# A change to a kernel

A Trainium2 kernel in Tile. Each change is traced through the code before it is run; then its result is given, and at the end why.

## The inputs

From the reference program:

~~~python
kernel_name = 'mk_seq_postln_d4_jaxref_r8_66d21c'
~~~

The reference program's inputs, by name, type and shape:

~~~text
L0_attn_tokens: float32 [8, 256, 128]
L0_attn_norm_w: float32 [128]
L0_attn_a: float32 [16, 64, 64]
L0_attn_b: float32 [16, 8, 64]
L0_attn_c: float32 [16, 64, 8]
L0_attn_skip: float32 [16, 8]
L0_attn_w_out: float32 [128, 128]
L0_attn_b_out: float32 [128]
L0_ffn_router_w: float32 [8, 128]
L0_ffn_w1: float32 [8, 128, 256]
L0_ffn_w2: float32 [8, 256, 128]
L1_attn_latent_queries: float32 [1, 64, 16, 8]
L1_attn_W_k: float32 [128, 128]
L1_attn_W_v: float32 [128, 128]
L1_attn_W_g: float32 [1024, 128]
L1_attn_W_p: float32 [128, 128]
L1_ffn_gate_w: float32 [64, 128]
L1_ffn_gate_bias: float32 [64]
L1_ffn_eg_w: float32 [64, 64, 128]
L1_ffn_eu_w: float32 [64, 64, 128]
L1_ffn_ed_w: float32 [64, 128, 64]
L1_ffn_sg_w: float32 [128, 128]
L1_ffn_su_w: float32 [128, 128]
L1_ffn_sd_w: float32 [128, 128]
L2_attn_Wq: float32 [128, 128]
L2_attn_Wk: float32 [128, 128]
L2_attn_Wv: float32 [128, 256]
L2_attn_Wg: float32 [128, 256]
L2_attn_Wgk: float32 [128, 4]
L2_attn_bgk: float32 [4]
L2_attn_Wo: float32 [256, 128]
L2_attn_gnorm_w: float32 [64]
L2_ffn_router_w: float32 [160, 128]
L2_ffn_expert_bias: float32 [160]
L2_ffn_w_gate: float32 [160, 64, 128]
L2_ffn_w_down: float32 [160, 128, 64]
L2_ffn_w_gate_shared: float32 [64, 128]
L2_ffn_w_down_shared: float32 [128, 64]
L3_attn_ln1_w: float32 [6, 128]
L3_attn_ln1_b: float32 [6, 128]
L3_attn_wq: float32 [6, 128, 128]
L3_attn_wk: float32 [6, 128, 128]
L3_attn_wv: float32 [6, 128, 128]
L3_attn_wo: float32 [6, 128, 128]
L3_attn_bo: float32 [6, 128]
L3_attn_ln2_w: float32 [6, 128]
L3_attn_ln2_b: float32 [6, 128]
L3_attn_w1: float32 [6, 128, 512]
L3_attn_w2: float32 [6, 512, 128]
L3_ffn_router_prob: float32 [4, 256, 4]
L3_ffn_norm_w: float32 [128]
L3_ffn_norm_b: float32 [128]
L3_ffn_q_w: float32 [128, 128]
L3_ffn_q_b: float32 [128]
L3_ffn_k_w: float32 [128, 128]
L3_ffn_k_b: float32 [128]
L3_ffn_v_w: float32 [128, 128]
L3_ffn_v_b: float32 [128]
L3_ffn_o_w: float32 [128, 128]
L3_ffn_o_b: float32 [128]
~~~

## The kernel

This version passes the check below. Parts that the changes do not touch are left out, as marked.

~~~python
from contextlib import ExitStack
import numpy as np
import concourse.bass as bass
import concourse.tile as tile
from concourse import mybir
from concourse.masks import make_identity
from concourse._compat import with_exitstack
F32 = mybir.dt.float32
I32 = mybir.dt.int32
U32 = mybir.dt.uint32
AF = mybir.ActivationFunctionType
ALU = mybir.AluOpType
AX = mybir.AxisListType
P = 128
B, T, D = 8, 256, 128
NT = B * T
NG = 4
GT = NT // NG
HT = NT // 2
TILE, BLOCK = 64, 8
EXPERTS, TOP = 160, 8
NEG = -1.0e30
class Lane:
    def __init__(self, tc, ctx, i):
        self.i = i
        self.small = ctx.enter_context(tc.tile_pool(name=f"small{i}", bufs=3))
        self.ps = ctx.enter_context(tc.tile_pool(name=f"ps_{i}", bufs=2, space=bass.MemoryType.PSUM))
        self.work = None
@with_exitstack
def tile_post_ln_blocks(ctx: ExitStack, tc: tile.TileContext, I, out: bass.AP):
    nc = tc.nc
    V, S, G, PE = nc.vector, nc.scalar, nc.gpsimd, nc.tensor
    const = ctx.enter_context(tc.tile_pool(name="const", bufs=1))
    lanes = [Lane(tc, ctx, i) for i in range(2)]
    norms = [ctx.enter_context(tc.tile_pool(name=f"norm{g}", bufs=2)) for g in range(NG)]
    xs = [ctx.enter_context(tc.tile_pool(name=f"xs{g}", bufs=2)) for g in range(NG)]
    dram = ctx.enter_context(tc.tile_pool(name="dram", bufs=1, space=bass.MemoryType.DRAM))
    def bank(pool):
        return pool.tile([P, 512], F32, tag=pool.name, name=pool.name)
    def quarters(t):
        return t.rearrange("p (a b) -> p a b", b=P)
    def load(pool, key, tag=None):
        ap = I[key]
        t = pool.tile(list(ap.shape), F32, tag=tag or key, name=tag or key)
        nc.sync.dma_start(out=t, in_=ap)
        return t
    def load_row(pool, key):
        n = I[key].shape[1]
        t = pool.tile([P, n], F32, tag=key, name=key)
        nc.sync.dma_start(out=t, in_=I[key].partition_broadcast(P))
        return t
    ident = const.tile([P, P], F32, tag="ident", name="ident")
    make_identity(nc, ident)
    magic = const.tile([P, 16], U32, tag="magic", name="magic")
    V.memset(magic, 0x5F3759E0)
    ones = const.tile([P, 160], F32, tag="ones", name="ones")
    V.memset(ones, 1.0)
    def bc_last(ap, n):
        return ap.unsqueeze(len(ap.shape)).to_broadcast(list(ap.shape) + [n])
    def inv_sqrt(pool, var, n, eps, scale=1.0):
        def t(tag, dt=F32):
            return pool.tile([P, n], dt, tag=f"{tag}{n}", name=tag)
# ... lines 63 to 76 left out
    def normalize(g, dst, src, eps=1e-5):
        st = norms[g].tile([P, 4, 6], F32, tag="bn_st", name="bn_st")
        mv = norms[g].tile([P, 4, 2], F32, tag="bn_mv", name="bn_mv")
# ... lines 80 to 83 left out
        off = norms[g].tile([P, 2], F32, tag="bn_off", name="bn_off")
# ... lines 85 to 93 left out
    def transpose4(src, pool):
        ps = quarters(bank(pool))
        for j in range(4):
            PE.transpose(ps[:, j, :], src[:, j, :], ident)
        return ps
    x, xT = [None] * NG, [None] * NG
    acc = [None] * NG
    def tokens(g, src):
        t = xs[g].tile([P, 4, D], F32, tag="x", name="x")
        normalize(g, t, src)
        return t
    def transposed(ln, g, src):
        t = xtp[g].tile([P, GT], F32, tag="xT", name="xT")
        S.copy(quarters(t), transpose4(src, ln.ps))
        return t
    def mixed(ln, g, src):
        x[g] = tokens(g, src)
        xT[g] = transposed(ln, g, x[g])
    def close(ln, g):
        y = xs[g].tile([P, GT], F32, tag="x", name="y")
        V.tensor_tensor(y, acc[g], xT[g], ALU.add)
        x[g] = tokens(g, transpose4(quarters(y), ln.ps))
        xT[g] = transposed(ln, g, x[g])
    def l0_attn(x):
        TB = 16
        cols = [slice(32 * c, 32 * c + 32) for c in range(4)]
        sides = [slice(0, 64), slice(64, 128)]
        with ExitStack() as es:
            wp = es.enter_context(tc.tile_pool(name="l0w", bufs=1))
            wk = es.enter_context(tc.tile_pool(name="l0k", bufs=2))
# ... lines 124 to 132 left out
            xnT = wp.tile([P, T // 2, 2, B], F32, tag="xnT", name="xnT")
            xd = wp.tile([P, T // 2, 2, 2, B], F32, tag="xd", name="xd")
            outsT = wp.tile([P, B, T], F32, tag="outsT", name="outsT")
            states = []
            for h in range(2):
                states.append([])
                for k in range(2):
                    t = wp.tile([P, TB * 4 * 32 + 8], F32, tag=f"st{h}{k}", name=f"st{h}{k}")
                    (V if h else G).memset(t, 0.0)
                    states[h].append(t)
            for g in range(NG):
                sq = wk.tile([P, 4, D], F32, tag="sq", name="sq")
                G.tensor_tensor(out=sq, in0=x[g], in1=x[g], op=ALU.mult)
                ms = lanes[g % 2].small.tile([P, 4], F32, tag="ms", name="ms")
                V.tensor_reduce(ms, sq, AX.X, ALU.add)
                r = inv_sqrt(norms[g], ms, 4, 1e-4, 1.0 / D)
                xs = wk.tile([P, 4, D], F32, tag="xs", name="xs")
# ... lines 150 to 162 left out
            ps_m = es.enter_context(tc.tile_pool(name="ps_s", bufs=4, space=bass.MemoryType.PSUM))
            HB = TB // 2
            def inputs(n):
# ... lines 166 to 169 left out
                def product(u, h, s, c):
                    return PE.matmul(
                        us[h][sides[c], :, u, s, :, c, :],
                        lhsT=b_sb[:, u, 4 * h + 2 * s + c, :],
                        rhs=xd[:, n // 2 : (n + HB) // 2, u, :, :],
                        start=(u == 0 and s == 0),
                        stop=False,
                        skip_group_check=True,
                    )
# ... lines 179 to 182 left out
                return us, todo
            def outputs(blk):
                st = [states[h][blk % 2][:, : TB * 4 * 32] for h in range(2)]
                st = [t.rearrange("p (t u k e z b) -> p t u k e z b", t=TB // 2, u=2, k=4, e=2, z=2) for t in st]
# ... lines 187 to 190 left out
                def product(u, k, q):
                    return PE.matmul(
                        pm[cols[q], u],
                        lhsT=c_sb[:, u, 2 * q + k, :],
                        rhs=st[q // 2][:, :, u, 2 * (q % 2) + k, :, 1, :],
                        start=(u == 0 and k == 0),
                        stop=(u == 1 and k == 1),
                        skip_group_check=True,
                    )
                def finish():
                    for u in range(2):
                        o = outsT[:, :, blk * TB : (blk + 1) * TB].rearrange("p b (t u) -> p t u b", u=2)[:, :, u]
                        V.scalar_tensor_tensor(o, xnT[:, ts, u], skip, pm[:, u, :, 0], ALU.mult, ALU.add)
                        V.tensor_tensor(o, pm[:, u, :, 1], o, ALU.add)
# ... lines 205 to 211 left out
            def in_turn(m):
                nonlocal last
                if last is not None:
                    behind(m.ins, last, "steps in turn")
                last = m.ins
            outs, finish, ended = [], None, [[], []]
            prev = [states[h][1][:, (TB - 1) * 128 :] for h in range(2)]
            for n in range(T):
# ... lines 220 to 226 left out
                for h in range(2):
# ... lines 228 to 244 left out
                    if t == 0 and blk > 1:
                        tc.add_manual_dep(
# ... lines 247 to 266 left out
            for g in range(NG):
                xb = wk.tile([P, 4, D], F32, tag="sq", name="xb")
# ... lines 269 to 283 left out
    def experts(half, name, units, func, comb_d, rows, gated=False, shared=None, also=None):
# ... lines 285 to 288 left out
        def down(w, h, g, begin, end):
            PE.matmul(acc[g], lhsT=w, rhs=h, start=begin, stop=end, skip_group_check=True)
        def run(u, wg, wu, wd, bc, begin, end):
            for i, g in enumerate(half):
                pg = bank(ps_m)
                PE.matmul(pg, lhsT=wg, rhs=xT[g], start=True, stop=True)
                h = mp.tile([P, GT], F32, tag="h", name="h", bufs=4)
# ... lines 296 to 308 left out
        for u in range(units):
            c = u % chunk
            if c == 0:
                w = []
                for part in ("g", "u", "d") if gated else ("g", "d"):
                    t = mp.tile([P, chunk, P], F32, tag="w" + part, name="w" + part)
                    nc.sync.dma_start(out=t, in_=I[f"{name}_w{part}"][:, u : u + chunk, :])
                    w.append(t)
            if rows(u) != have:
                have = rows(u)
                bc = mp.tile([P, HT], F32, tag="bc", name="bc")
                n = P // len(have)
                for i, e in enumerate(have):
                    nc.sync.dma_start(
                        out=bc[i * n : (i + 1) * n, :], in_=comb_d[e : e + 1, :].partition_broadcast(n)
                    )
            run(
                u, w[0][:, c, :], w[1][:, c, :] if gated else None, w[-1][:, c, :], bc,
                u == 0, u == units - 1 and shared is None,
            )
        if shared is not None:
            run(units, *shared, None, False, True)
        while todo:
            down(*todo.pop(0))
    def l0_experts(half):
        experts(half, "F0", 16, AF.Gelu, comb0[half[0] // 2], lambda u: [u // 2], also=clear)
    def l1_experts(half):
        experts(half, "F1", 32, AF.Silu, comb1[half[0] // 2], lambda u: [2 * u, 2 * u + 1], True, shared1)
    def clear(h, u, i, after):
        n = places // (4 * P)
        at = u * 2 + i
        for b in range(at * n // 32, (at + 1) * n // 32):
            ld = nc.sync.dma_start(
                out=placed[h][b * 4 * P : (b + 1) * 4 * P, :].rearrange("(p c) d -> p c d", c=4),
                in_=zero.unsqueeze(1).to_broadcast([P, 4, D]),
            ).ins
            tc.add_manual_dep(
                ld, after.name, mybir.DependencyInfo(mybir.DependencyClass.Sync, mybir.DependencyReason.DATA),
                reason="behind the scan",
            )
    def to_dram(ln, g, comb_d, cg, n):
        ps = bank(ln.ps)
        for j in range(4):
            PE.transpose(ps[:n, j * P : (j + 1) * P], cg[:, j, :], ident)
        ct = ln.route.tile([P, GT], F32, tag="ct", name="ct")[:n]
        S.copy(ct, ps[:n])
        nc.sync.dma_start(out=comb_d[g // 2][:, (g % 2) * GT : (g % 2 + 1) * GT], in_=ct)
    own_blocks = EXPERTS // BLOCK
    blocks = own_blocks + HT * TOP // TILE // BLOCK
    places = blocks * BLOCK * TILE
    chosen, upto, count, weight = [None] * NG, [None] * NG, [None] * NG, [None] * NG
    row, share, placed_at = [None] * NG, [None] * NG, [None] * NG
    sums = [None] * NG
    placing = [[], []]
    rest = [None]
    piece_of = [None, None]
    def behind(ins, other, why):
        tc.add_manual_dep(
            ins, other.name, mybir.DependencyInfo(mybir.DependencyClass.NoSync, mybir.DependencyReason.DATA), reason=why
        )
    def pause(after):
        m = G.memset(idle, 0.0).ins
        behind(m, after, "a rest between transfers")
        rest[0] = m
    def ranks(ln, g, sel, cg, rk, part):
        n = EXPERTS
        chosen[g], weight[g] = sel, cg
        V.tensor_tensor(part[:, 0, :], sel[:, 0, :], sel[:, 1, :], ALU.add)
        for j in range(2):
            V.tensor_tensor(part[:, j + 1, :], part[:, j, :], sel[:, j + 2, :], ALU.add)
        for h in range(2):
            ps = bank(ln.ps)[:, : 2 * n].rearrange("p (a b) -> p a b", b=n)
            PE.matmul(ps, lhsT=upper, rhs=sel[:, 2 * h : 2 * h + 2, :], start=True, stop=False, skip_group_check=True)
            if h == 0:
                PE.matmul(ps[:, 1, :], lhsT=ones[:, :P], rhs=sel[:, 0, :], start=False, stop=True, skip_group_check=True)
            else:
                PE.matmul(ps, lhsT=ones[:, :P], rhs=part[:, :2, :], start=False, stop=True, skip_group_check=True)
            S.copy(rk[:, 2 * h : 2 * h + 2, :], ps)
        pc = bank(ln.ps)[:, :n]
        PE.matmul(pc, lhsT=ones[:, :P], rhs=part[:, 2, :], start=True, stop=True)
        cnt = pp.tile([P, EXPERTS], F32, tag=f"cnt{g % 2}", name="cnt")
        V.tensor_copy(cnt, pc)
        upto[g], count[g] = rk, cnt
    def plan(half):
        n = EXPERTS
        def t(tag, dt=F32):
            return pp.tile([P, n], dt, tag=tag, name=tag)
        c0, c1 = (count[g] for g in half)
        whole, size, end, jump = t("whole", U32), t("size"), t("end"), t("jump")
        V.tensor_tensor(size, c0, c1, ALU.add)
        V.tensor_scalar(size, size, TILE - 1.0, TILE - 1.0, ALU.add, ALU.max)
        V.tensor_copy(whole, size)
        V.tensor_scalar(whole, whole, 0xFFFFFFFF - (TILE - 1), None, ALU.bitwise_and)
        V.tensor_scalar(size, whole, -float(TILE), 0.0, ALU.add, ALU.max)
        V.tensor_tensor_scan(end, ones, size, 0.0, ALU.mult, ALU.add)
        et = pp.tile([P, 1], F32, tag="et", name="et")
        own = t("own_c")
        V.scalar_tensor_tensor(own, end, tile_at, ones, ALU.is_le, ALU.mult, accum_out=et)
        ei = pp.tile([P, 16], I32, tag="ei", name="ei", bufs=2)
        V.tensor_scalar(et, et, n - 1.0, 16.0, ALU.min, ALU.mult)
        V.tensor_scalar(ei, pieces, et, None, ALU.add)
        V.tensor_tensor(end, end, size, ALU.subtract)
        V.scalar_tensor_tensor(jump, end, TILE * (n - 1.0), first_at, ALU.add, ALU.subtract)
        placing[half[0] // 2] = []
        for g, c in zip(half, (None, c0)):
            place(lanes[g % 2], g, c, jump)
        piece_of[half[0] // 2] = ei
    def lay_out(hf, k, after):
        n = I["F2_w"].shape[1]
        t = gp.tile([P, 8, D], F32, tag="got", name="got").rearrange("p a b -> p (a b)")
        G.indirect_dma_start(t, None, I["F2_w"], bass.IndirectOffsetOnAxis(piece_of[hf][:, k : k + 1], 0))
        behind(nc.sync.dma_start(out=further[hf][:, k * n : (k + 1) * n], in_=t).ins, after, "paced by blocks")
    def place(ln, g, before, jump):
        n, k, h = EXPERTS, TOP, g // 2
        at = upto[g]
        if before is not None:
            V.tensor_tensor(at, at, before.unsqueeze(1).to_broadcast([P, 4, n]), ALU.add)
        far = parts(ln, "gw", n)[0]
        V.scalar_tensor_tensor(
            far, at, float(TILE), jump.unsqueeze(1).to_broadcast([P, 4, n]), ALU.is_gt, ALU.mult
        )
        V.tensor_tensor(at, at, first_at.unsqueeze(1).to_broadcast([P, 4, n]), ALU.add)
        V.tensor_tensor(at, at, far, ALU.add)
        V.tensor_tensor(at, at, chosen[g], ALU.mult)
        p8 = ln.pick.tile([P, 4, 8], F32, tag="p8", name="p8")
        for j in range(4):
            V.max(out=p8[:, j, :], in_=at[:, j, :])
        p, q, rw = (ln.pick.tile([P, 4, k], U32, tag=f"pl{i}", name=f"pl{i}") for i in range(3))
        V.tensor_scalar(p, p8[:, :, :k], -1.0, None, ALU.add)
        V.tensor_scalar(rw, p, P - 1, 2, ALU.bitwise_and, ALU.logical_shift_left)
        V.tensor_scalar(q, p, 7, 3, ALU.logical_shift_right, ALU.bitwise_and)
        V.tensor_tensor(rw, rw, q, ALU.bitwise_or)
        V.tensor_scalar(p, p, 0xFFFFFFFF - (TILE * BLOCK - 1), None, ALU.bitwise_and)
        V.tensor_tensor(rw, rw, p, ALU.bitwise_or)
        row[g] = rw
        for j in range(4):
            for c in range(k):
                i = G.indirect_dma_start(
                    placed[h][:, :], bass.IndirectOffsetOnAxis(rw[:, j, c : c + 1], 0), x[g][:, j, :], None
                ).ins
                group = f"place{h}"
                if placing[h]:
                    tc.declare_no_dep(i, group=group, reason="no two tokens have the same row")
                tc.add_to_no_dep_group(group, i)
                placing[h].append(i)
                if rest[0] is not None:
                    behind(i, rest[0], "a rest between transfers")
                pause(i)
        placed_at[g] = at, p8
    def shares(ln, g):
        n, k = EXPERTS, TOP
        at, p8 = placed_at[g]
        w8 = ln.pick.tile([P, 4, 8], F32, tag="w8", name="w8")
        junk = ln.pick.tile([P, n], F32, tag="junk", name="junk", bufs=1)
        for j in range(4):
            for c in range(k):
                V.scalar_tensor_tensor(
                    junk, at[:, j, :], p8[:, j, c : c + 1], weight[g][:, j, :], ALU.is_equal, ALU.mult,
                    accum_out=w8[:, j, c : c + 1],
                )
        share[g] = w8
    def shared(ln, g):
        wg, wd = shared2
        m = wd.shape[0]
        h_ = silu2(ln.pick, m, bank(ln.ps), wg, xT[g])
        py = quarters(bank(ln.ps))
        for j in range(4):
            PE.matmul(py[:, j, :], lhsT=h_[:, j * P : (j + 1) * P], rhs=wd, start=True, stop=True)
        y = xs[g].tile([P, 4, D], F32, tag="x", name="yb")
        V.scalar_tensor_tensor(y, py, 0.5, x[g], ALU.mult, ALU.add)
        sums[g] = y
    def silu2(pool, m, ps, w, src):
        ps = ps[:m]
        PE.matmul(ps, lhsT=w, rhs=src, start=True, stop=True)
        t = pool.tile([P, GT], F32, tag="sh", name="sh", bufs=1)[:m]
        S.activation(t, ps, AF.Tanh, scale=0.5)
        V.scalar_tensor_tensor(t, t, 1.0, ps, ALU.add, ALU.mult)
        return t
    def routed_experts(half):
        hf = half[0] // 2
        n = TILE
        for blk in range(blocks):
            rows = slice(blk * BLOCK * TILE, (blk + 1) * BLOCK * TILE)
            xb = sp.tile([P, 4, D], F32, tag="xb", name="xb")
            ld = nc.sync.dma_start(out=xb, in_=placed[hf][rows, :].rearrange("(p c) d -> p c d", c=4)).ins
            for i in placing[hf]:
                tc.add_manual_dep(
                    ld, i.name, mybir.DependencyInfo(mybir.DependencyClass.Sync, mybir.DependencyReason.DATA),
                    reason="rows of the block",
                )
            if blk < 16:
                lay_out(hf, blk, ld)
            w = sp.tile([P, BLOCK * 2 * TILE], F32, tag="w", name="w")
            wg = w[:, : BLOCK * n].rearrange("p (i c) -> p i c", c=n)
            wd = w[:, BLOCK * n :].rearrange("p (i c) -> p i c", c=D)
            if blk < own_blocks:
                es = slice(blk * BLOCK, (blk + 1) * BLOCK)
                nc.sync.dma_start(out=wg, in_=I["F2_wg"][:, es, :])
                nc.sync.dma_start(out=wd, in_=I["F2_wd"][:, es.start // 2 : es.stop // 2, :])
            else:
                at = (blk - own_blocks) * BLOCK
                f = further[hf][at : at + BLOCK, :]
                nc.sync.dma_start(out=wg, in_=f[:, : P * n].rearrange("i (p c) -> p i c", c=n))
                f = f[:, P * n :].rearrange("(i e) (r c) -> e r i c", e=2, c=D)
                for e in range(2):
                    nc.sync.dma_start(out=wd[e * n : (e + 1) * n], in_=f[e])
            xg = sp.tile([P, GT], F32, tag="xg", name="xg")
            V.tensor_copy(quarters(xg), transpose4(xb, ps_m))
            h = sp.tile([P, GT // 2], F32, tag="h", name="h")
            pg = bank(ps_m)[:, : GT // 2]
            pt = pg.rearrange("p (a b) -> p a b", b=n)
            for i in range(BLOCK):
                PE.matmul(
                    pt[i % 2 * n : (i % 2 + 1) * n, i // 2, :],
                    lhsT=wg[:, i, :], rhs=xg[:, i * n : (i + 1) * n], start=True, stop=True,
                )
            S.activation(h, pg, AF.Tanh, scale=0.5)
            V.scalar_tensor_tensor(h, h, 1.0, pg, ALU.add, ALU.mult)
            h = h.rearrange("p (a b) -> p a b", b=n)
            po = quarters(bank(ps_o))
            for i in range(BLOCK):
                k = slice(i % 2 * n, (i % 2 + 1) * n)
                PE.matmul(po[k, i // 2, :], lhsT=h[k, i // 2, :], rhs=wd[k, i // 2, :], start=True, stop=True)
            ob = sp.tile([P, 4, D], F32, tag="ob", name="ob")
            S.copy(ob, po)
            S.dma_start(out=made[hf][rows, :].rearrange("(p c) d -> p c d", c=4), in_=ob)
    def gather(ln, g):
        y = sums[g]
        for j in range(4):
            got = gp.tile([P, 8, D], F32, tag="got", name="got")
            for c in range(TOP):
                i = G.indirect_dma_start(
                    got[:, c, :], None, made[g // 2][:, :], bass.IndirectOffsetOnAxis(row[g][:, j, c : c + 1], 0)
                ).ins
                behind(i, rest[0], "a rest between transfers")
                pause(i)
            for c in range(TOP):
                V.scalar_tensor_tensor(
                    y[:, j, :], got[:, c, :], share[g][:, j, c : c + 1], y[:, j, :], ALU.mult, ALU.add
                )
        x[g] = tokens(g, y)
    def top_k(ln, dst, vals, work, n, k):
        m8 = ln.small.tile([P, 8], F32, tag="m8", name="m8")
        w2 = ln.pick.tile([P, 168], F32, tag="m_rep", name="m_rep", bufs=2)[:, : n + 8 - k]
        V.max(out=m8, in_=work)
        if k < 8:
            V.memset(m8[:, k:], NEG)
        V.match_replace(out=w2, in_to_replace=m8, in_values=work, imm_value=2.0 * NEG)
        V.tensor_tensor(dst, vals, w2[:, :n], ALU.not_equal)
        return m8
    def logits_of(ln, g, w, n):
        ps = bank(ln.ps)[:, : 4 * n].rearrange("p (a b) -> p a b", b=n)
        for j in range(4):
            PE.matmul(ps[:, j, :], lhsT=xT[g][:, j * P : (j + 1) * P], rhs=w, start=True, stop=True)
        return ps
    def route_tile(ln, n, tag):
        return ln.route.tile([P, 264], F32, tag=tag, name=tag)[:, : 4 * n].rearrange("p (a b) -> p a b", b=n)
    def parts(ln, tag, *sizes):
        t = ln.work.tile([P, sum(4 * n for n in sizes)], F32, tag=tag, name=tag)
        at, out = 0, []
        for n in sizes:
            out.append(t[:, at : at + 4 * n].rearrange("p (a b) -> p a b", b=n))
            at += 4 * n
        return out
    def divide(ln, sel, n, eps, scale):
        sm = ln.small.tile([P, 4], F32, tag="sm", name="sm")
        V.tensor_reduce(sm, sel, AX.X, ALU.add)
        if eps:
            V.tensor_scalar(sm, sm, eps, None, ALU.add)
        V.reciprocal(sm, sm)
        if scale != 1.0:
            V.tensor_scalar(sm, sm, scale, None, ALU.mult)
        V.tensor_tensor(sel, sel, bc_last(sm, n), ALU.mult)
    def l0_route(ln, g):
        lg, sel, ex = route_tile(ln, 14, "r1"), route_tile(ln, 8, "r2"), route_tile(ln, 8, "r3")
        ps = logits_of(ln, g, router0, 8)
        V.memset(lg[:, :, 8:], NEG)
        V.tensor_copy(lg[:, :, :8], ps)
        for j in range(4):
            m8 = top_k(ln, sel[:, j, :], lg[:, j, :8], lg[:, j, :], 8, 2)
            V.tensor_scalar(ex[:, j, :], lg[:, j, :8], m8[:, 0:1], None, ALU.subtract)
        S.activation(ex, ex, AF.Exp)
        V.tensor_tensor(ex, ex, sel, ALU.mult)
        divide(ln, ex, 8, 0.0, 1.0)
        to_dram(ln, g, comb0, ex, 8)
    def l1_route(ln, g):
# ... lines 595 to 597 left out
        gs = ln.small.tile([P, 4, 12], F32, tag="gs", name="gs")
        V.memset(gs[:, :, 8:], NEG)
        V.tensor_reduce(gs[:, :, :8], sc.rearrange("p a (g e) -> p a g e", e=8), AX.X, ALU.max)
        gm = ln.small.tile([P, 4, 8], F32, tag="gm", name="gm")
# ... lines 602 to 634 left out
    def l1_attn(es):
        H, L = 16, 64
        sc = 1.0 / np.sqrt(8.0)
        wp = es.enter_context(tc.tile_pool(name="a1w", bufs=1))
        for ln in lanes:
            ln.work = es.enter_context(tc.tile_pool(name=f"a1k{ln.i}", bufs=1))
# ... lines 641 to 644 left out
        def run(ln, g):
            wk = ln.work
            kT = wk.tile([P, 4, L], F32, tag="kT", name="kT")
            vs = wk.tile([P, 2, D], F32, tag="vs", name="vs")
            pT = wk.tile([P, 2, 8, P], F32, tag="pT", name="pT")
            xa = wk.tile([P, 4, L], F32, tag="xa", name="xa")
# ... lines 651 to 654 left out
            t = wk.tile([P, 4, L], F32, tag="rope", name="rope")
# ... lines 656 to 667 left out
            for jj in range(4):
# ... lines 669 to 672 left out
                s = wk.tile([P, 8, L], F32, tag="s", name="s", bufs=2)
# ... lines 674 to 676 left out
                m = ln.small.tile([P, 8], F32, tag="m", name="m")
# ... lines 678 to 680 left out
                z = ln.small.tile([P, 8], F32, tag="z", name="z")
# ... lines 682 to 689 left out
            xb = wk.tile([P, 4, D], F32, tag="s", bufs=2, name="xb")
            wT = wk.tile([P, GT], F32, tag="s", bufs=2, name="wT")
            for b in range(2):
                at = wk.tile([P, 8, D], F32, tag="at", name="at")
# ... lines 694 to 698 left out
                gT = wk.tile([P, 8, T], F32, tag="gT", name="gT")
                for h in range(2):
                    i = 2 * b + h
                    gs = wk.tile([P, H, L], F32, tag="gs", name="gs", bufs=2)
                    m = ln.small.tile([P, H], F32, tag="gm", name="gm")
# ... lines 704 to 713 left out
                    z = ln.small.tile([P, H], F32, tag="gz", name="gz")
# ... lines 715 to 732 left out
    def l2_attn(es):
        H, DK, DV = 4, 32, 64
        wp = es.enter_context(tc.tile_pool(name="a2w", bufs=1))
        for ln in lanes:
            ln.work = es.enter_context(tc.tile_pool(name=f"a2k{ln.i}", bufs=1))
# ... lines 738 to 741 left out
        def run(ln, g):
            wk, small = ln.work, ln.small
            qT = wk.tile([P, GT], F32, tag="qT", name="qT")
            kT = wk.tile([P, GT], F32, tag="kT", name="kT")
            z = small.tile([P, 4, H], F32, tag="z", name="z")
# ... lines 747 to 749 left out
            e = small.tile([P, 4, H], F32, tag="e", name="e")
# ... lines 751 to 756 left out
            zb = wk.tile([P, 4, H, P], F32, tag="zb", name="zb")
# ... lines 758 to 763 left out
            ncum = small.tile([P, 4, H], F32, tag="ncum", name="ncum")
# ... lines 765 to 769 left out
            vs = wk.tile([P, 4, H * DV], F32, tag="vs", name="vs")
            gw = wk.tile([P, 4, H, DV], F32, tag="gw", name="gw")
# ... lines 772 to 778 left out
            xb = wk.tile([P, 4, D], F32, tag="xb", name="xb")
            oTs = []
            for b in range(2):
                c0, c1 = b * T, b * T + P
                decs = []
                for h in range(H):
# ... lines 785 to 787 left out
                    dec = wk.tile([P, 3 * P], F32, tag="dec", name="dec", bufs=5)
# ... lines 789 to 808 left out
                o = wk.tile([P, 8, DV], F32, tag="o", name="o", bufs=2)
                po = po.rearrange("p (a d) -> p a d", d=DV)
                S.activation(o, po, AF.Square)
                ms = small.tile([P, 8], F32, tag="ms", name="ms")
# ... lines 813 to 816 left out
                oT = wk.tile([P, 4, P], F32, tag="oT", name="oT", bufs=2)
# ... lines 818 to 830 left out
    def l3_attn(es):
        H, DH, DEPTH = 8, 16, 6
        wp = es.enter_context(tc.tile_pool(name="a3w", bufs=1))
# ... lines 834 to 837 left out
        def normed(ln, g, src, k, i):
            zn = ln.work.tile([P, 4, D], F32, tag="zn", name="zn")
            normalize(g, zn, src)
            t = ln.work.tile([P, GT], F32, tag="nT", name="nT")
            S.activation(
                quarters(t), transpose4(zn, ln.ps), AF.Identity,
                bias=lnp[k + "_b"][:, i : i + 1], scale=lnp[k + "_w"][:, i : i + 1],
            )
            return t
        def layer(ln, g, y, i, wqv, wkk, wo, w1, w2):
            wk, small = ln.work, ln.small
            nT = normed(ln, g, y, "ln1", i)
            qs = wk.tile([P, 4 * H, DH], F32, tag="qs", name="qs")
            vs = wk.tile([P, 4, D], F32, tag="vs", name="vs")
            for hf in range(2):
# ... lines 853 to 858 left out
                m = small.tile([P, 2 * H], F32, tag="qm", name="qm")
# ... lines 860 to 863 left out
            z = small.tile([P, 4 * H], F32, tag="qz", name="qz")
# ... lines 865 to 869 left out
            ek = wk.tile([P, 2, T], F32, tag="ek", name="ek")
            nm = small.tile([P, 2], F32, tag="nm", name="nm")
            kz = small.tile([P, 2], F32, tag="kz", name="kz")
# ... lines 873 to 879 left out
            ks = wk.tile([P, 4, D], F32, tag="ks", name="ks")
            S.copy(ks, transpose4(ek.rearrange("p b (t c) -> p (b t) c", c=P), ln.ps))
            qT = wk.tile([P, GT], F32, tag="qT", name="qT")
            S.copy(quarters(qT), transpose4(qs.rearrange("p (j h) d -> p j (h d)", h=H), ln.ps))
            pc = quarters(bank(ln.ps))
            cx = wk.tile([P, 2, D], F32, tag="cx", name="cx")
# ... lines 886 to 898 left out
            aT = wk.tile([P, GT], F32, tag="zn", name="aT")
# ... lines 900 to 903 left out
            y1 = wk.tile([P, 4, D], F32, tag="y1", name="y1")
# ... lines 905 to 907 left out
            hT = wk.tile([P, 4, GT], F32, tag="hT", name="hT")
# ... lines 909 to 920 left out
            y2 = wk.tile([P, 4, D], F32, tag="y2", name="y2")
            V.tensor_tensor(y2, po, y1, ALU.add)
            return y2
        def run(half):
            for g in half:
                lanes[g].work = es.enter_context(tc.tile_pool(name=f"a3k{g}", bufs=1))
            return lambda: layers(half)
        def layers(half):
            y = {g: x[g] for g in half}
            for i in range(DEPTH):
                for g in half:
                    y[g] = layer(lanes[g], g, y[g], i, *w[i])
            for g in half:
                ln = lanes[g]
                xb = ln.work.tile([P, 4, D], F32, tag="zn", name="xb")
                V.tensor_tensor(xb, y[g], x[g], ALU.add)
                x[g] = tokens(g, xb)
        return run
    def l3_ffn(es):
        H, DH, SEG = 8, 16, 64
        width = [D >> e for e in range(4)]
        sc = D**-0.5
        wp = es.enter_context(tc.tile_pool(name="f3w", bufs=1))
# ... lines 944 to 947 left out
        for ln in lanes[:2]:
            ln.vals = wp.tile([P, 4, H, 32], F32, tag=f"vs{ln.i}", name=f"vs{ln.i}")
            G.memset(ln.vals, 1.0)
            ln.maxima = wp.tile([P, 2, 2, 2, 4, 32], F32, tag=f"mx{ln.i}", name=f"mx{ln.i}")
            G.memset(ln.maxima, 0.0)
            lanes[ln.i + 2].vals, lanes[ln.i + 2].maxima = ln.vals, ln.maxima
        ob = wp.tile([P, 2, D], F32, tag="ob", name="ob")
# ... lines 955 to 960 left out
        def run(ln, g, banks):
            wk = ln.work
            turn = [0]
            def score():
                turn[0] += 1
                return bank(banks[turn[0] % len(banks)])
            zn = wk.tile([P, 4, D], F32, tag="zn", name="zn")
            normalize(g, zn, x[g])
            nT = wk.tile([P, GT], F32, tag="nT", name="nT")
            S.activation(quarters(nT), transpose4(zn, ln.ps), AF.Identity, bias=nb, scale=nw)
            nT = nT.rearrange("p (b e c) -> p b e c", b=2, e=4)
            qk = wk.tile([P, 2, 2, GT], F32, tag="hT", name="qk")
# ... lines 973 to 996 left out
            at = wk.tile([P, 4, D], F32, tag="qs", name="at")
# ... lines 998 to 1009 left out
            for b in range(2):
# ... lines 1011 to 1015 left out
                oT = wk.tile([P, 2, T], F32, tag="ek", name="oT")
                for r in range(2):
# ... lines 1018 to 1023 left out
                    for j in range(4):
                        ex = wk.tile([P, 2, T], F32, tag=("vs", "ks", "qT", "y2")[j], name="ex")
# ... lines 1026 to 1028 left out
                    for t in range(2):
                        for j in range(4):
# ... lines 1031 to 1033 left out
                            )
                    S.copy(oT[:, r, :], po)
                pz = transpose4(oT.rearrange("p r (i c) -> p (r i) c", c=P), ln.ps)
                pz = pz.rearrange("p (r i) (j c) -> p r i j c", r=2, c=32)
                z = ln.small.tile([P, 2, 2, 4], F32, tag="qz", name="z")
                V.reciprocal(z, pz[:, :, :, :, DH])
                for r in range(2):
                    V.tensor_tensor(
                        at[:, 2 * b : 2 * b + 2, 64 * r : 64 * r + 64].rearrange("p i (j d) -> p i j d", d=DH),
                        pz[:, r, :, :, :DH], bc_last(z[:, r, :, :], DH), ALU.mult,
                    )
            aT = wk.tile([P, 4, P], F32, tag="nT", name="aT")
            S.copy(aT, transpose4(at, ln.ps))
            py = quarters(bank(ln.ps))
            xb = wk.tile([P, 4, D], F32, tag="y1", name="xb")
            for t in range(2):
# ... lines 1050 to 1055 left out
                for s in range(2):
                    m, sp = width[2 * t + s], slice(s * SEG, (s + 1) * SEG)
                    for b in range(2):
                        PE.matmul(pyt[sp, b, :m], lhsT=aT[:m, 2 * b + t, sp], rhs=wo[:m, :m], start=True, stop=True)
                    V.tensor_tensor(xbt[sp, :, :m], pyt[sp, :, :m], xbt[sp, :, :m], ALU.add)
            xn = tokens(g, xb)
            nc.sync.dma_start(out=out[g * GT : (g + 1) * GT, :].rearrange("(j p) d -> p j d", p=P), in_=xn)
        return run
    first, second = (0, 1), (2, 3)
    def stage(run, route, half):
        for g in half:
            ln = lanes[g % 2]
            close(ln, g)
            run(ln, g)
            route(ln, g)
    def gathers(half):
        for g in half:
            gather(lanes[g % 2], g)
    with ExitStack() as moe:
        mw = moe.enter_context(tc.tile_pool(name="moe_s", bufs=1, side="right"))
        pp = moe.enter_context(tc.tile_pool(name="plan", bufs=1, side="right"))
        xtp = [moe.enter_context(tc.tile_pool(name=f"xtp{g}", bufs=1, side="right")) for g in range(NG)]
        for ln in lanes:
            ln.pick = moe.enter_context(tc.tile_pool(name=f"pick{ln.i}", bufs=2, side="right"))
        first_at = mw.tile([P, EXPERTS], F32, tag="first_at", name="first_at")
        G.iota(first_at, pattern=[[TILE, EXPERTS]], base=0, channel_multiplier=0, allow_small_or_imprecise_dtypes=True)
        pieces = mw.tile([P, 16], F32, tag="pieces", name="pieces")
        G.iota(pieces, pattern=[[1, 16]], base=0, channel_multiplier=0, allow_small_or_imprecise_dtypes=True)
        comb0 = [dram.tile([8, HT], F32, tag=f"comb0{h}", name=f"comb0{h}") for h in range(2)]
        comb1 = [dram.tile([64, HT], F32, tag=f"comb1{h}", name=f"comb1{h}") for h in range(2)]
        idle = mw.tile([P, 832], F32, tag="idle", name="idle")
        x0 = []
        with ExitStack() as es:
            xp = es.enter_context(tc.tile_pool(name="x0", bufs=NG))
            for g in range(NG):
                x0.append(xp.tile([P, 4, D], F32, tag="x0", name="x0"))
                nc.sync.dma_start(
                    out=x0[g], in_=I["x"][g * GT : (g + 1) * GT, :].rearrange("(j p) d -> p j d", p=P)
                )
            router0, router1, router2 = (load(mw, k) for k in ("F0_router", "F1_gate_w", "F2_router"))
            upper, tile_at = load(mw, "upper"), load(mw, "tile_at")
            bias1, bias2 = load_row(mw, "F1_gate_bias"), load_row(mw, "F2_bias")
            shared1 = tuple(load(mw, k) for k in ("F1_sg", "F1_su", "F1_sd"))
            shared2 = load(mw, "F2_sg"), load(mw, "F2_sd")
            zero = mw.tile([P, D], F32, tag="zero", name="zero")
            V.memset(zero, 0.0)
            l0_attn(x0)
        placed = [dram.tile([places, D], F32, tag=f"placed{h}", name=f"placed{h}") for h in range(2)]
        made = [dram.tile([places, D], F32, tag=f"made{h}", name=f"made{h}") for h in range(2)]
        further = [dram.tile([P, P * P], F32, tag=f"further{h}", name=f"further{h}") for h in range(2)]
        ps_m, ps_o = (
            moe.enter_context(tc.tile_pool(name=k, bufs=2, space=bass.MemoryType.PSUM)) for k in ("ps_m", "ps_o")
        )
        sp = moe.enter_context(tc.tile_pool(name="sp", bufs=2, side="right"))
        gp = moe.enter_context(tc.tile_pool(name="got", bufs=2, side="right"))
        es = moe.enter_context(ExitStack())
        with ExitStack() as dense:
            mp = dense.enter_context(tc.tile_pool(name="moe", bufs=2, side="right"))
            for ln in lanes:
                ln.route = dense.enter_context(tc.tile_pool(name=f"route{ln.i}", bufs=1, side="right"))
            for g in range(NG):
                l0_route(lanes[g % 2], g)
            l0_experts(first)
            run = l1_attn(es)
            stage(run, l1_route, first)
            l0_experts(second)
            stage(run, l1_route, second)
            l1_experts(first)
            es.close()
            run = l2_attn(es)
            stage(run, l2_route, first)
            plan(first)
            l1_experts(second)
        routed_experts(first)
        for g in first:
            shares(lanes[g % 2], g)
        stage(run, l2_route, second)
        plan(second)
        gathers(first)
        es.close()
        layers = l3_attn(ctx)
        run = layers(first)
        routed_experts(second)
        for g in second:
            shares(lanes[g % 2], g)
        gathers(second)
    lanes += [Lane(tc, ctx, i) for i in (2, 3)]
    last = l3_ffn(ctx)
    run()
    for g in first:
        last(lanes[g], g, [lanes[0].ps, lanes[1].ps])
    layers(second)()
    for g in second:
        last(lanes[g], g, [lanes[g].ps, lanes[g % 2].ps])
def _layout(d):
    a = {k: np.asarray(v) for k, v in d.items()}
    f = np.float32
    o = {"x": a["L0_attn_tokens"].reshape(NT, D)}
    stacks = [
        [[4 * q + h for h in pair] for q in range(4) for pair in order]
        for order in (((0, 1), (2, 3)), ((0, 2), (1, 3)))
    ]
    za = np.zeros((2, 64, 2, 8, 64), f)
    zb = np.zeros((16, 8, 2, 8, 64), f)
    zc = np.zeros((2, 64, 2, 8, 4, 8), f)
    zd = np.zeros((16, 8, 2, 2), f)
    for u in range(2):
        for i, stack in enumerate(stacks[u]):
            for e, h in enumerate(stack):
                za[e, :, u, i, :] = a["L0_attn_a"][h]
                zb[h, :, u, i, :] = a["L0_attn_b"][h]
                zc[e, :, 1 - u, i, h % 4, :] = a["L0_attn_c"][h]
                zd[h, :, u, e] = a["L0_attn_norm_w"].reshape(16, 8)[h]
    o["L0_a"] = za.reshape(P, 2, 8, 64)
    o["L0_b"] = zb.reshape(P, 2, 8, 64)
    o["L0_c"] = zc.reshape(P, 2, 8, 32)
    o["L0_norm_d"] = zd.reshape(P, 4)
    o["L0_norm_w"] = a["L0_attn_norm_w"].reshape(P, 1)
    o["L0_skip"] = a["L0_attn_skip"].reshape(P, 1)
    o["L0_w_outT"] = a["L0_attn_w_out"].T
    o["L0_b_out"] = a["L0_attn_b_out"].reshape(1, D)
    def rows_of(w):
        return w.reshape(-1, P, w.shape[-1]).transpose(1, 0, 2)
    o["F0_router"] = a["L0_ffn_router_w"].T
    o["F0_wg"] = a["L0_ffn_w1"].transpose(1, 0, 2).reshape(P, 16, P)
    o["F0_wd"] = rows_of(a["L0_ffn_w2"].reshape(-1, D))
    wk = a["L1_attn_W_k"]
    o["A1_wk"] = wk.T
    o["A1_wks"] = wk.reshape(64, 2, D)[:, ::-1].reshape(D, D).T
    o["A1_wv"], o["A1_wg"], o["A1_wp"] = (a["L1_attn_W_" + k].T for k in "vgp")
    z = np.zeros((16, 8, 8, 2, 64), f)
    for h in range(16):
        z[h, :, h // 2, h % 2, :] = a["L1_attn_latent_queries"][0, :, h, :].T
    o["A1_q"] = z.reshape(P, 8, P)
    inv = f(1.0) / f(10000.0) ** (np.arange(0, 8, 2, dtype=f) / f(8))
    pos = (128 * np.arange(2)[:, None] + np.arange(64)[None]).astype(f)
    ang = pos[None] * inv[(np.arange(P) % 8) // 2][:, None, None]
    o["A1_cos"] = np.cos(ang).astype(f)
    o["A1_sin"] = (np.sin(ang) * np.where(np.arange(P) % 2, 1, -1)[:, None, None]).astype(f)
    lat = np.arange(P)
    o["A1_cmask"] = np.where(np.arange(64)[None] <= lat[:, None] % 64, 0, NEG).astype(f)
    o["A1_bmask"] = (
        (2 * np.arange(8)[None, :, None] + lat[:, None, None] // 64) == lat[None, None, :] // 8
    ).astype(f)
    o["F1_gate_w"] = a["L1_ffn_gate_w"].T
    o["F1_gate_bias"] = a["L1_ffn_gate_bias"].reshape(1, 64)
    for k in "gu":
        o["F1_w" + k] = a[f"L1_ffn_e{k}_w"].reshape(-1, D).T.reshape(P, 32, P)
    o["F1_wd"] = rows_of(a["L1_ffn_ed_w"].transpose(0, 2, 1).reshape(-1, D))
    o["F1_sg"], o["F1_su"], o["F1_sd"] = (a[f"L1_ffn_{k}_w"].T for k in ("sg", "su", "sd"))
    w, d = a["L2_ffn_w_gate"].transpose(0, 2, 1), a["L2_ffn_w_down"].transpose(0, 2, 1)
    o["F2_wg"], o["F2_wd"] = w.transpose(1, 0, 2), d.reshape(-1, P, D).transpose(1, 0, 2)
    o["F2_w"] = np.concatenate([w.reshape(160, -1), d.reshape(160, -1)], 1).reshape(160 * 16, P * 8)
    o["F2_router"] = a["L2_ffn_router_w"].T
    o["F2_bias"] = a["L2_ffn_expert_bias"].reshape(1, 160)
    o["F2_sg"] = a["L2_ffn_w_gate_shared"].T
    o["F2_sd"] = a["L2_ffn_w_down_shared"].T
    o["upper"] = np.triu(np.ones((P, P), f))
    o["tile_at"] = (TILE * np.arange(P, dtype=f)).reshape(P, 1)
    o["A2_wq"], o["A2_wk"], o["A2_wgk"] = (a["L2_attn_" + k] for k in ("Wq", "Wk", "Wgk"))
    o["A2_wvg"] = np.concatenate([a["L2_attn_Wv"], a["L2_attn_Wg"]], 1)
    o["A2_bgk"] = a["L2_attn_bgk"].reshape(1, 4)
    o["A2_gnorm"] = np.tile(a["L2_attn_gnorm_w"], 2).reshape(P, 1)
    o["A2_wo"] = rows_of(a["L2_attn_Wo"])
    later = np.arange(T)[None] >= np.arange(P)[:, None]
    o["A2_tri"] = later.astype(f)
    o["A2_mask"] = np.where(later, 0, NEG).astype(f)
    for k in ("ln1_w", "ln1_b", "ln2_w", "ln2_b"):
        o["A3_" + k] = a["L3_attn_" + k].T
    o["A3_bo"] = a["L3_attn_bo"].reshape(1, -1)
    o["A3_hmask"] = (lat[:, None] // 16 == lat[None] // 16).astype(f)
    for i in range(6):
        o[f"A3_wqv{i}"] = np.concatenate([a["L3_attn_wq"][i], a["L3_attn_wv"][i]], 1)
        for k in ("wk", "wo", "w1"):
            o[f"A3_{k}{i}"] = a["L3_attn_" + k][i]
        o[f"A3_w2{i}"] = rows_of(a["L3_attn_w2"][i])
    def spread(w):
        z = np.zeros(w.shape[:-1] + (2, 4, 32), w.dtype)
        z[..., :16] = w.reshape(w.shape[:-1] + (2, 4, 16))
        return z.reshape(w.shape[:-1] + (2, P))
    for k in "qk":
        o["F3_" + k] = spread(a[f"L3_ffn_{k}_w"].T)
        o[f"F3_{k}b"] = spread(a[f"L3_ffn_{k}_b"]).T.copy()
    o["F3_kb"][16::32] = 1.0
    o["F3_v"], o["F3_o"] = a["L3_ffn_v_w"].T, a["L3_ffn_o_w"].T
    o["F3_vb"], o["F3_ob"] = (a[f"L3_ffn_{k}_b"].reshape(1, D) for k in "vo")
    o["F3_norm_w"], o["F3_norm_b"] = (a[f"L3_ffn_norm_{k}"].reshape(P, 1) for k in "wb")
    return {k: np.ascontiguousarray(v) for k, v in o.items()}
def kernel(**inputs):
    import concourse.bacc as _bacc
# ... lines 1246 to 1249 left out
    for name, a in _layout(inputs).items():
        arrays[f"in_{name}_dram"] = a
        args[name] = nc.dram_tensor(
            f"in_{name}_dram", a.shape, mybir.dt.from_np(a.dtype), kind="ExternalInput"
        ).ap()
    out = nc.dram_tensor("out_0_dram", (NT, D), F32, kind="ExternalOutput").ap()
# ... lines 1256 to 1260 left out
~~~

## The check

Each version is built for the chip and then run in the instruction-level simulator with its race detector on. The run must end, and the outputs must be finite and agree with the reference within bounds. A version can fail by a data race, a semaphore race, a deadlock, NaN or inf, wrong values, a read of memory that it has not written, or a refusal by the build. The simulator fills memory that was never written with NaN and refuses most reads of bytes that still belong to an earlier tile. Tile gives a tile its slot at its first write; tiles of one tag take their slots in the order in which the code first writes them, while other ready work may be reordered; a deadlock over slots is found when the kernel is built.

## Change 1, to the kernel above

~~~diff
--- before.py
+++ after.py
@@ -361,15 +361,16 @@
     sums = [None] * NG
     placing = [[], []]
     rest = [None]
-    piece_of = [None, None]
+    tile_of = [None, None]
     def behind(ins, other, why):
         tc.add_manual_dep(
             ins, other.name, mybir.DependencyInfo(mybir.DependencyClass.NoSync, mybir.DependencyReason.DATA), reason=why
         )
     def pause(after):
-        m = G.memset(idle, 0.0).ins
-        behind(m, after, "a rest between transfers")
-        rest[0] = m
+        for _ in range(3):
+            after, last = G.memset(idle, 0.0).ins, after
+            behind(after, last, "a rest between transfers")
+        rest[0] = after
     def ranks(ln, g, sel, cg, rk, part):
         n = EXPERTS
         chosen[g], weight[g] = sel, cg
@@ -404,20 +405,17 @@
         et = pp.tile([P, 1], F32, tag="et", name="et")
         own = t("own_c")
         V.scalar_tensor_tensor(own, end, tile_at, ones, ALU.is_le, ALU.mult, accum_out=et)
-        ei = pp.tile([P, 16], I32, tag="ei", name="ei", bufs=2)
-        V.tensor_scalar(et, et, n - 1.0, 16.0, ALU.min, ALU.mult)
-        V.tensor_scalar(ei, pieces, et, None, ALU.add)
+        V.tensor_scalar(et, et, n - 1.0, None, ALU.min)
+        pe = bank(lanes[0].ps)[:1, :P]
+        PE.transpose(pe, et, ident)
+        ei = pp.tile([1, P], I32, tag="ei", name="ei", bufs=2)
+        V.tensor_copy(ei, pe)
         V.tensor_tensor(end, end, size, ALU.subtract)
         V.scalar_tensor_tensor(jump, end, TILE * (n - 1.0), first_at, ALU.add, ALU.subtract)
         placing[half[0] // 2] = []
+        tile_of[half[0] // 2] = ei
         for g, c in zip(half, (None, c0)):
             place(lanes[g % 2], g, c, jump)
-        piece_of[half[0] // 2] = ei
-    def lay_out(hf, k, after):
-        n = I["F2_w"].shape[1]
-        t = gp.tile([P, 8, D], F32, tag="got", name="got").rearrange("p a b -> p (a b)")
-        G.indirect_dma_start(t, None, I["F2_w"], bass.IndirectOffsetOnAxis(piece_of[hf][:, k : k + 1], 0))
-        behind(nc.sync.dma_start(out=further[hf][:, k * n : (k + 1) * n], in_=t).ins, after, "paced by blocks")
     def place(ln, g, before, jump):
         n, k, h = EXPERTS, TOP, g // 2
         at = upto[g]
@@ -496,39 +494,43 @@
                     ld, i.name, mybir.DependencyInfo(mybir.DependencyClass.Sync, mybir.DependencyReason.DATA),
                     reason="rows of the block",
                 )
-            if blk < 16:
-                lay_out(hf, blk, ld)
-            w = sp.tile([P, BLOCK * 2 * TILE], F32, tag="w", name="w")
-            wg = w[:, : BLOCK * n].rearrange("p (i c) -> p i c", c=n)
-            wd = w[:, BLOCK * n :].rearrange("p (i c) -> p i c", c=D)
+            w = sp.tile([P, BLOCK * 3 * n], F32, tag="w", name="w")
             if blk < own_blocks:
                 es = slice(blk * BLOCK, (blk + 1) * BLOCK)
+                wg = w[:, : BLOCK * n].rearrange("p (i c) -> p i c", c=n)
+                wd = w[:, BLOCK * n : 2 * BLOCK * n].rearrange("p (i c) -> p i c", c=D)
                 nc.sync.dma_start(out=wg, in_=I["F2_wg"][:, es, :])
                 nc.sync.dma_start(out=wd, in_=I["F2_wd"][:, es.start // 2 : es.stop // 2, :])
+                wd = [wd[i % 2 * n : (i % 2 + 1) * n, i // 2, :] for i in range(BLOCK)]
             else:
                 at = (blk - own_blocks) * BLOCK
-                f = further[hf][at : at + BLOCK, :]
-                nc.sync.dma_start(out=wg, in_=f[:, : P * n].rearrange("i (p c) -> p i c", c=n))
-                f = f[:, P * n :].rearrange("(i e) (r c) -> e r i c", e=2, c=D)
-                for e in range(2):
-                    nc.sync.dma_start(out=wd[e * n : (e + 1) * n], in_=f[e])
+                es = nc.values_load_multi_w_load_instructions(
+                    tile_of[hf][:, at : at + BLOCK], engines=[mybir.EngineType.SP], min_val=0, max_val=EXPERTS - 1,
+                    skip_runtime_bounds_check_because="the numbers are held between 0 and the last expert",
+                )[1]
+                wg = w.rearrange("p (i c) -> p i c", c=3 * n)
+                for i, e in enumerate(es):
+                    nc.sync.dma_start(
+                        out=wg[:, i, :], in_=I["F2_w"][bass.ds(e, 1), :, :].rearrange("e p c -> p (e c)")
+                    )
+                wd = [wg[i % 2 * n : (i % 2 + 1) * n, i, n:] for i in range(BLOCK)]
             xg = sp.tile([P, GT], F32, tag="xg", name="xg")
             V.tensor_copy(quarters(xg), transpose4(xb, ps_m))
-            h = sp.tile([P, GT // 2], F32, tag="h", name="h")
             pg = bank(ps_m)[:, : GT // 2]
             pt = pg.rearrange("p (a b) -> p a b", b=n)
             for i in range(BLOCK):
                 PE.matmul(
                     pt[i % 2 * n : (i % 2 + 1) * n, i // 2, :],
-                    lhsT=wg[:, i, :], rhs=xg[:, i * n : (i + 1) * n], start=True, stop=True,
-                )
+                    lhsT=wg[:, i, :n], rhs=xg[:, i * n : (i + 1) * n], start=True, stop=True,
+                )
+            h = xg[:, : GT // 2]
             S.activation(h, pg, AF.Tanh, scale=0.5)
             V.scalar_tensor_tensor(h, h, 1.0, pg, ALU.add, ALU.mult)
             h = h.rearrange("p (a b) -> p a b", b=n)
             po = quarters(bank(ps_o))
             for i in range(BLOCK):
                 k = slice(i % 2 * n, (i % 2 + 1) * n)
-                PE.matmul(po[k, i // 2, :], lhsT=h[k, i // 2, :], rhs=wd[k, i // 2, :], start=True, stop=True)
+                PE.matmul(po[k, i // 2, :], lhsT=h[k, i // 2, :], rhs=wd[i], start=True, stop=True)
             ob = sp.tile([P, 4, D], F32, tag="ob", name="ob")
             S.copy(ob, po)
             S.dma_start(out=made[hf][rows, :].rearrange("(p c) d -> p c d", c=4), in_=ob)
@@ -1079,11 +1081,9 @@
             ln.pick = moe.enter_context(tc.tile_pool(name=f"pick{ln.i}", bufs=2, side="right"))
         first_at = mw.tile([P, EXPERTS], F32, tag="first_at", name="first_at")
         G.iota(first_at, pattern=[[TILE, EXPERTS]], base=0, channel_multiplier=0, allow_small_or_imprecise_dtypes=True)
-        pieces = mw.tile([P, 16], F32, tag="pieces", name="pieces")
-        G.iota(pieces, pattern=[[1, 16]], base=0, channel_multiplier=0, allow_small_or_imprecise_dtypes=True)
         comb0 = [dram.tile([8, HT], F32, tag=f"comb0{h}", name=f"comb0{h}") for h in range(2)]
         comb1 = [dram.tile([64, HT], F32, tag=f"comb1{h}", name=f"comb1{h}") for h in range(2)]
-        idle = mw.tile([P, 832], F32, tag="idle", name="idle")
+        idle = mw.tile([P, 176], F32, tag="idle", name="idle")
         x0 = []
         with ExitStack() as es:
             xp = es.enter_context(tc.tile_pool(name="x0", bufs=NG))
@@ -1102,7 +1102,6 @@
             l0_attn(x0)
         placed = [dram.tile([places, D], F32, tag=f"placed{h}", name=f"placed{h}") for h in range(2)]
         made = [dram.tile([places, D], F32, tag=f"made{h}", name=f"made{h}") for h in range(2)]
-        further = [dram.tile([P, P * P], F32, tag=f"further{h}", name=f"further{h}") for h in range(2)]
         ps_m, ps_o = (
             moe.enter_context(tc.tile_pool(name=k, bufs=2, space=bass.MemoryType.PSUM)) for k in ("ps_m", "ps_o")
         )
@@ -1205,7 +1204,7 @@
     o["F1_sg"], o["F1_su"], o["F1_sd"] = (a[f"L1_ffn_{k}_w"].T for k in ("sg", "su", "sd"))
     w, d = a["L2_ffn_w_gate"].transpose(0, 2, 1), a["L2_ffn_w_down"].transpose(0, 2, 1)
     o["F2_wg"], o["F2_wd"] = w.transpose(1, 0, 2), d.reshape(-1, P, D).transpose(1, 0, 2)
-    o["F2_w"] = np.concatenate([w.reshape(160, -1), d.reshape(160, -1)], 1).reshape(160 * 16, P * 8)
+    o["F2_w"] = np.concatenate([w, np.tile(d, (1, 2, 1))], 2)
     o["F2_router"] = a["L2_ffn_router_w"].T
     o["F2_bias"] = a["L2_ffn_expert_bias"].reshape(1, 160)
     o["F2_sg"] = a["L2_ffn_w_gate_shared"].T
~~~

### Trace

1. Hunks, in order.
 - `piece_of` becomes `tile_of`. `pause` issues three memsets of `idle` instead of one.
 - `plan`: `et` is clipped but not scaled; it is transposed into a bank of `lanes[0].ps`; `ei` becomes [1, 128] I32 (tag "ei", bufs=2); `tile_of` is set before `place`.
 - `lay_out` is removed, with its use of tag "got" and of `further`.
 - `routed_experts`: `w` is [128, 1536]; later blocks load eight expert numbers into SP registers and issue eight DMAs from `I["F2_w"]`; `wd` is a list; tag "h" goes and `h` is a view of `xg`.
 - `pieces` and `further` go; `idle` is 176 wide.
 - `_layout`: `F2_w` is a concat of `w` and a doubled `d`.

2. `pause`: does `after, last = G.memset(idle, 0.0).ins, after` chain properly? Trip 1 with transfer i: the right side gives (m1, i), so after=m1, last=i, and `behind(m1, i)`. Trip 2 gives `behind(m2, m1)`, trip 3 `behind(m3, m2)`. Then `rest[0] = m3`. The next transfer goes behind m3. `last` is assigned in `pause`, so it is local and does not touch the `last = l3_ffn(ctx)` outside.

3. The neighbours on GpSimd are indirect DMAs and more memsets. The memsets all write `idle`, which nothing reads, with tracked write-after-write on one tile. The edges are NoSync and run forward in program order, so no cycle comes of them. The rest falls from 832 to 528 columns plus two more instructions, which is time only: order of data between `placed` writes and block loads comes from the Sync dependencies in `routed_experts`, which remain.

4. `plan`: `et` holds, for partition p, the count of experts with end <= 64p, then `V.tensor_scalar(et, et, n - 1.0, None, ALU.min)` holds it to 0..159. `PE.transpose(pe, et, ident)` has in [128, 1], ident [128, 128], out [1, 128] F32 in one bank. `to_dram` uses the same form with 8 columns. Out is `et.T @ ident`, so pe[0, p] = et[p]. TensorE reads SBUF and writes PSUM, and fp32 out is legal.

5. `V.tensor_copy(ei, pe)` reads PSUM and writes SBUF I32, 128 values on one partition, all whole numbers below 160, exact in fp32. The bank comes from tag ps_0 with two slots; its reader is that copy, and it is released after it. No later reader holds it, so slots in `lanes[0].ps` turn over and `shares`, `place` and `gather` do not depend on it in a ring.

6. Is `ei` written before it is read? `tile_of[half[0] // 2] = ei` runs inside `plan(first)`, called before `routed_experts(first)`; `plan(second)` comes before `routed_experts(second)`. Two allocations, bufs=2: each half has its own slot. Pool `pp` lives in `moe`, which encloses both calls. No stale name: `piece_of`, `pieces`, `further` and `lay_out` have no printed user left.

7. Tile numbers. blocks - own_blocks = 1024*8/64/8 = 16. Block 20 reads `[:, 0:8]`, block 28 reads `[:, 64:72]`, block 35 reads `[:, 120:128]`, the end of [1, 128]. The old path read rows `at` to `at + BLOCK` of `further`, and partition p of `further` held the 16 pieces of expert et[p]. The same expert reaches the same tile.

8. Bounds: `min_val=0, max_val=EXPERTS - 1` with the check skipped. Step 4 gives 0..159, so `bass.ds(e, 1)` stays inside the 160 experts.

9. `F2_w` shape: `w` comes from the gate transposed, [160, 128, 64] (128 is D, 64 the width used by `F2_wg`). `d` is [160, 64, 128]; `np.tile(d, (1, 2, 1))` gives [160, 128, 128]. Concatenation on axis 2 gives [160, 128, 192]. Each DMA source is `e p c -> p (e c)`, [128, 192], with e of size 1; destination `wg[:, i, :]` is [128, 192] in w's 8*192 = 1536 columns. Sizes agree and runs are 768 bytes.

10. Weights used. Gate: `wg[:, i, :n]` is the first 64 columns of slot i. Down: `wg[i % 2 * n : ..., i, n:]` is [64, 128]. For i=0, partitions 0-63 hold d rows 0-63. For i=1, partitions 64-127 hold the second copy, again d rows 0-63. For i=7, partitions 64-127, columns 7*192+64 to 1535. The left operand `h[k, i // 2, :]` starts at the same partition as `wd[i]`, 0 or 64, so row groups match.

11. Own blocks: `wg` is columns 0-511 as [128, 8, 64], `wd` columns 512-1023 as [128, 4, 128]. `wd[5]` is partitions 64-127, index 2, the former operand. Columns 1024-1535 are neither written nor read there, so NaN fill is not touched. The comprehension reads the old `wd` before the name is rebound, since its outer iterable is `range(BLOCK)` and the whole list is built first.

12. Does `h = xg[:, : GT // 2]` destroy data still wanted? All eight gate matmuls read `xg` before the activation is written in program order. The activation reads all of `pg`, which matmul i=7 fills last, and Tile also tracks write-after-read on `xg`. The Trainium skill states that matmuls start and complete in program order. Nothing afterwards reads the transposed `xg`. The second half stays idle.

13. The activation writes [128, 256] into the view, then the VectorE op reads `h` from SBUF and `pg` from PSUM: one PSUM tensor input, as the Trainium skill requires of VectorE. The down matmuls then read `h`; tracked read-after-write. The next block's `xg` takes the other of two slots, and the one after waits on the release following those matmuls.

14. Removed waits: `further` carried write-then-read ordering between SWDGE loads, stores and weight loads. Its replacement reads an external input that nobody writes. What remains is the register load after `V.tensor_copy(ei, pe)`, which Tile can see as a read of `ei`, and the DMAs after the register load on the same SP stream.

15. Could SP hang? A register load of block 20 waits for the `ei` of its own half. `ei` depends on counts and on one ps_0 bank, not on any output of `routed_experts` in that half. For the second half, `plan(second)` comes in code before those loads. No ring shows.

16. Registers: 8 values per block, 128 per half, all ready once `ei` is. If loads were pulled far ahead of DMAs that wait for w's two slots, many would be live. How the builder allocates and schedules them is not printed, and no limit is stated; this stays an open build risk, along with the (e c) merge over a register slice.

17. Space per partition: w +4096, tag h -2048, idle -2624, pieces -64, ei +896; net about +256 bytes. The total cannot be formed since many tiles are left out (parts of `l0_attn`, `l1_route`, `l2_route` and others).

18. No fault follows from the printed lines. The riskiest new access is the SP register read of `tile_of[hf]` leading to a dynamic DMA; it is closed by the assignment of `tile_of` in `plan` after `V.tensor_copy(ei, pe)` and by the clip to 159. The forecast is a pass, with a refusal by the build over registers or space as the main alternative.

Verdict before the run: it passes the check (chance of passing: 77 in 100).

### Result

The version passed the check. It also gave the right result on a Trainium2 chip.

## Why change 1 passed

A near version failed with a data race:

~~~text
PsumBankConflict: PSUM bank conflict (core 0): PE WRITE(ps_o_9419) and the earlier PE WRITE(ps_o_9419) both use PSUM bank 6, partitions 0-31, and nothing orders them: the earlier instruction is PE instruction #4182 and engine PE is only synchronized with PE instructions through #4174. PSUM collision: two Tensor Engine matmuls from different row tiles (stationary operands at SBUF partitions 0 and 64, tiling mode 64x64) write the same PSUM bank quadrant (partitions 0-63 and 0-63) without ordering. The PE array runs different row tiles of one tiling mode concurrently; on trn2 this is NRT error 1004 (PSUM_COLLISION) at 4 or more fp32 columns per matmul and silently wrong sums at 1-2 columns.
[cut]
~~~

From that version to this one (the hunks that bear on the fault; 2 others are left out):

~~~diff
--- before.py
+++ after.py
@@ -504,21 +509,27 @@
                     skip_runtime_bounds_check_because="the numbers are held between 0 and the last expert",
                 )[1]
+                wg = w.rearrange("p (i c) -> p i c", c=3 * n)
                 for i, e in enumerate(es):
                     nc.sync.dma_start(
-                        out=w[:, i, :], in_=I["F2_w"][bass.ds(e, 1), :, :].rearrange("e p c -> p (e c)")
+                        out=wg[:, i, :], in_=I["F2_w"][bass.ds(e, 1), :, :].rearrange("e p c -> p (e c)")
                     )
+                wd = [wg[i % 2 * n : (i % 2 + 1) * n, i, n:] for i in range(BLOCK)]
             xg = sp.tile([P, GT], F32, tag="xg", name="xg")
             V.tensor_copy(quarters(xg), transpose4(xb, ps_m))
-            pg = bank(ps_m)
+            pg = bank(ps_m)[:, : GT // 2]
+            pt = pg.rearrange("p (a b) -> p a b", b=n)
             for i in range(BLOCK):
-                at = slice(i * n, (i + 1) * n)
-                PE.matmul(pg[:, at], lhsT=w[:, i, : 2 * n], rhs=xg[:, at], start=True, stop=True)
-            S.activation(xg, pg, AF.Tanh, scale=0.5)
-            V.scalar_tensor_tensor(xg, xg, 1.0, pg, ALU.add, ALU.mult)
+                PE.matmul(
+                    pt[i % 2 * n : (i % 2 + 1) * n, i // 2, :],
+                    lhsT=wg[:, i, :n], rhs=xg[:, i * n : (i + 1) * n], start=True, stop=True,
+                )
+            h = xg[:, : GT // 2]
+            S.activation(h, pg, AF.Tanh, scale=0.5)
+            V.scalar_tensor_tensor(h, h, 1.0, pg, ALU.add, ALU.mult)
+            h = h.rearrange("p (a b) -> p a b", b=n)
             po = quarters(bank(ps_o))
             for i in range(BLOCK):
-                at, k = slice(i * n, (i + 1) * n), slice(i % 2 * n, (i % 2 + 1) * n)
-                for s in (slice(0, n), slice(n, 2 * n)):
-                    PE.matmul(po[k, i // 2, s], lhsT=xg[s, at], rhs=w[s, i, 2 * n :], start=True, stop=True)
+                k = slice(i % 2 * n, (i % 2 + 1) * n)
+                PE.matmul(po[k, i // 2, :], lhsT=h[k, i // 2, :], rhs=wd[i], start=True, stop=True)
             ob = sp.tile([P, 4, D], F32, tag="ob", name="ob")
             S.copy(ob, po)
~~~

The place most easily broken is the down product, which splits the PE array into 64x64 tiles. Operands at partitions 0 and 64 use different row tiles, and these run concurrently.

The line that keeps it right is `PE.matmul(po[k, i // 2, :], lhsT=h[k, i // 2, :], rhs=wd[i], start=True, stop=True)`. One slice `k` picks both the stationary operand's partitions and the output's. Even `i` reads partitions 0-63 and writes 0-63; odd `i` reads 64-127 and writes 64-127. The two row tiles share the bank but never a quadrant. `np.tile(d, (1, 2, 1))` makes this possible for the later blocks, since odd slots find all of `d` on partitions 64-127.

The near version ran `po[k, i // 2, s]` with `lhsT=xg[s, at]` over both `s`. For `i` = 0, stationary operands at 0 and 64 both wrote partitions 0-63 of one bank. The message names exactly that: partitions 0 and 64, both writing 0-63, bank 6. Different column halves do not help.

The rule comes from the message and the PSUM page, which measured row tiles in one bank and quadrant colliding. The vendor guide quoted there is stricter: it says that different row tiles cannot access one bank at the same time, and names no exception by quadrant. The passing code has both row tiles write one bank, and its chip run was right.

The trace in hindsight. The nearest step is 10: "row groups match" checks that `h[k, ...]` and `wd[i]` start together, but never compares row tile with the output partitions of `po`, so the risk that sank the near version went unexamined. Step 12's program order was used for the gate products, which contract over all 128 partitions and so have no row tiles; it would not have covered the down products.

The byte sum in 17 recounts to +256. Step 14's tracking of the `ei` read and step 16's registers and `(e c)` merge rested on unprinted builder behaviour. The pass settles that this version builds, including the merge and registers, and that step 15's hang does not occur.

To carry over. When a change re-slices matmuls with a contraction of 64, list for each one the operands' start partition and the output's bank and partitions: two different row tiles of one tiling mode must not write one bank and quadrant unordered, even in disjoint columns.
